# A change to a kernel

A Trainium2 kernel in raw Bass. Each change is traced through the code before it is run; then its result is given, and at the end why.

## The inputs

The reference program's inputs, by name, type and shape:

~~~text
x: float32 [8, 256, 512]
cond_2048: float32 [8, 512]
L0_cond_Wq: float32 [256, 256]
L0_cond_Wk: float32 [256, 256]
L0_cond_Wv: float32 [256, 256]
L0_cond_b: float32 [1]
L0_ffn_gate_W_packed: int32 [4096, 256]
L0_ffn_gate_scales: float32 [4096, 16]
L0_ffn_up_W_packed: int32 [4096, 256]
L0_ffn_up_scales: float32 [4096, 16]
L0_ffn_down_W_packed: int32 [512, 2048]
L0_ffn_down_scales: float32 [512, 128]
~~~

## The kernel

This version passes the check below. Parts that the changes do not touch are left out, as marked.

~~~python
from contextlib import ExitStack
import concourse.bass as bass
import numpy as np
from concourse import mybir
P = 128
B, C, T = 8, 256, 512
F = 4096
NHEAD, DH = 16, 16
CK = C // P
TT = T // P
BLOCK = 32
QUADS = NHEAD // 4
UNIT_HEADS = P // DH
HALF = 64
SLOTS = NHEAD // 2
SEED_ROW = 48
MAX_ROW = 51
STACK_ROWS = 53
SEED_Q = 1024.0
MASK_K = 32768.0
MAX_K = 16.0
SCORE_SCALE = DH ** -0.5
Y_SCALE = 64.0
W_SCALE = 64.0
I_SCALE = 64.0
CODE_SCALE = 2.0 ** 6
UNITS = F // P
GROUP = 4
CHUNKS = B * C // 512
STEPS = CHUNKS * UNITS
RING = 2 * GROUP
IN_RING = GROUP + 1
AHEAD_UNITS = 3
# ... lines 34 to 39 stand in the diff
STACK_DMAS = 10
MAX_DMAS = 2
def build(nc, x, mask, bias, wq, wk, wv, packed, scales, out):
    f32, f16, f8, u32 = mybir.dt.float32, mybir.dt.float16, mybir.dt.float8e4, mybir.dt.uint32
    ALU, ACT, AX = mybir.AluOpType, mybir.ActivationFunctionType, mybir.AxisListType
    ctx = ExitStack()
    with ctx:
        def sb(name, shape, dt):
            return ctx.enter_context(nc.sbuf_tensor(name, shape, dt))
        def ps(name, shape, dt):
            return ctx.enter_context(nc.psum_tensor(name, shape, dt))
        def sem(name):
            return ctx.enter_context(nc.semaphore(name))
# ... lines 53 to 73 stand in the diff
        v_half = wide[:, 2 * stack:2 * stack + 2 * v_words].rearrange(
            "p (u n c d) -> p u n c d", u=2, n=TT * UNIT_HEADS, c=2)
        parts = wide[:, 2 * stack + 2 * v_words:].rearrange("p (u n q) -> p u n q", u=2, q=T)
        qk = [[[parts[:, u, 2 * s + i, :] for i in range(2)] for u in range(2)] for s in range(2)]
        small = sb("small", [P, 2560], f32)
        x_in = small[:, 0:1024].rearrange("p (k t) -> p k t", k=CK)
        w_parts = [[small[:, 1024 + i * 512:1024 + (i + 1) * 512].bitcast(f16).rearrange(
            "p (e k o) -> p e k o", e=2, k=CK)[:, e] for e in range(2)] for i in range(3)]
        gelu = sb("gelu", [P, 2, T], f32)
        inter = sb("inter", [P, T], f32)
        av_sb = sb("av_sb", [P, T], f32)
        y_f = sb("y_f", [P, TT, 64], f32)
        y_rec = sb("y_rec", [P, TT, 4], f32)
        maxima = sb("maxima", [P, 2, 16], f32)
        max_rows = [sb("max_hi", [16, P], f16), sb("max_lo", [16, P], f16)]
        ident = sb("ident", [P, P], f32)
        any_key = sb("any_key", [P, B], f32)
        act_warm = sb("act_warm", [1, 1], f32)
# ... lines 92 to 98 stand in the diff
        mask_s = big[0:B, 4608:5120]
        any_b = big[0:B, 5120:5121]
        bias_b = big[0:B, 5121:5122]
        bias_s = big[0:B, 5122:5123]
        bias_hi = big[0:B, 5124:5125].bitcast(f16)[:, 0:1]
        bias_lo = big[0:B, 5125:5126]
        seed = big[0:B, 5632:5632 + 768].bitcast(f16).rearrange("b (r t) -> b r t", r=3)
        any_dram = nc.dram_tensor("any_keys", [B, 1], f32, kind="Internal").ap()
        seed_dram = nc.dram_tensor("seed_rows", [B, 3, T], f16, kind="Internal").ap()
# ... lines 108 to 117 stand in the diff
            return psum[:, 2 + r % 2 if j < LAST_SHARED else 4 + r, :]
        proj_in = [sem(f"proj_in{i}") for i in range(3)]
# ... lines 120 to 132 left out
        x_hi_s = sem("x_hi_s")
# ... lines 134 to 154 left out
        score_mm = sem("score_mm")
# ... lines 156 to 161 left out
        y_hi_s = sem("y_hi_s")
        y_lo_s = sem("y_lo_s")
        dq_in = [sem("dq_in0"), sem("dq_in1")]
        dq_step = sem("dq_step")
        w_f_s = sem("w_f_s")
        w_hi_s = sem("w_hi_s")
        w_lo_s = sem("w_lo_s")
# ... lines 169 to 174 stand in the diff
        inter_s = sem("inter_s")
        in_hi_s = sem("in_hi_s")
        in_lo_s = sem("in_lo_s")
        sum_mm = sem("sum_mm")
# ... lines 179 to 181 left out
        pool_spare = nc.gpsimd.alloc_register("pool_spare")
        block = ctx.enter_context(nc.Block())
# ... lines 184 to 205 left out
        def plan(g, first, last, shared):
            tile = AHEAD + sum(steps.split().count("m") for steps in PLAN[:g])
            for step in (SHARED_PLAN if shared else PLAN)[g].split():
# ... lines 209 to 218 left out
                if step == "m":
                    quad, at = 1 + tile // 16, tile % 16
# ... lines 221 to 242 left out
        def ffn(c):
            for u in range(UNITS * c, UNITS * (c + 1)):
                for step in ("G0", "G1", "G2", "G3", "U0", "U1", "U2", "U3"):
                    yield u, step, None
                if u >= GROUP and u % GROUP == 0:
# ... lines 248 to 259 stand in the diff
            for n, (b, g, step, _) in enumerate(steps):
                if step == "YN" and g == 0 and b >= SOLO and b % 2 == 0:
                    places = [m for m in range(n, len(steps)) if steps[m][2] == "|"]
                    ready.append(places[1] + 1)
# ... lines 264 to 269 stand in the diff
                for b, g, step, arg in span:
                    yield "attention", b, g, step, arg
# ... lines 272 to 279 left out
        def wait_from(eng, sem, value):
            if not isinstance(value, int) or value > 0:
                eng.wait_ge(sem, value)
        def wait_apart(eng, spare, sem, value):
            eng.wait_ge(sem, value)
            eng.reg_mov(spare, 0)
# ... lines 286 to 293 left out
        def load_x(sp, b):
            sp.dma_start(x_in, x[b].rearrange("(k p) t -> p k t", p=P)).then_inc(x_loaded, 16)
        def load_unit(sp, n):
            wait_from(sp, w_f_s, n - 1)
            sp.dma_start(dq_nibbles[:, n % 2, 1], packed[n]).then_inc(dq_in[n % 2], 16)
            sp.dma_start(dq_scales[:, n % 2],
                         scales[n].unsqueeze(1).broadcast_to([8, 16, WORDS])).then_inc(dq_in[n % 2], 16)
        def spill_unit(sp, n):
            sp.wait_ge(w_lo_s, n + 1)
            sp.dma_start(w_dram[n], w_ring[:, n % RING]).then_inc(w_out[n % RING], 16)
        def reload_unit(sp, n):
# ... lines 305 to 311 stand in the diff
                sp.dma_start(out[(4 * c + r) * P:(4 * c + r + 1) * P, :], acc[:, r, :]).then_inc(stored, 16)
        def load_rows(sp, c):
            wait_from(sp, stored, 64 * c)
            sp.dma_start(acc[:, :, :], x.rearrange("b (k p) t -> p (b k) t", p=P)[:, 4 * c:4 * c + 4, :]).then_inc(acc_in, 16)
# ... lines 316 to 319 left out
        def fill_half(eng, b, side, u, e):
# ... lines 321 to 328 left out
            eng.dma_start(k_stack[r + SEED_ROW:r + SEED_ROW + 3, side, slots, :],
                          seed_dram[b].unsqueeze(1).broadcast_to([3, 4, T])).then_inc(stack_in[u], 16)
        def fill_stack(sp, b, side, u, again):
            sp.wait_ge(qk_out[u], 64 * b + 64)
            if again:
                sp.wait_ge(score_mm, 32 * (b - 2) + 16 * u + 16)
# ... lines 335 to 340 left out
                    "e h (t q) -> e (h t) q", q=P), max_rows[i][:, :]).then_inc(max_in, 16)
# ... lines 342 to 348 stand in the diff
            if n >= RING:
# ... lines 350 to 360 stand in the diff
            done, nibbles = DQ_STEPS * n, dq_nibbles[:, n % 2]
            if k == 0:
                dve.wait_ge(dq_in[n % 2], 32 * (n // 2) + 32)
                nc.vector.tensor_scalar(nibbles[:, 0], nibbles[:, 1], 4, None,
# ... lines 365 to 376 stand in the diff
            load_x(sp, 0)
# ... lines 378 to 400 left out
            load_rows(sp, 0)
            for kind, b, g, step, arg in schedule():
                if kind == "ffn":
                    u, c = b, b // UNITS
# ... lines 405 to 411 stand in the diff
                            spill_unit(sp, n)
                    elif step == "U0" and c and u % UNITS == 1:
# ... lines 414 to 419 stand in the diff
                        load_x(sp, b + 2)
# ... lines 421 to 424 left out
                elif step == "G1":
# ... lines 426 to 431 stand in the diff
        def _(pool):
# ... lines 433 to 437 left out
            nc.gpsimd.memset(v_rows[:, :, :, DH:DH + 1], 1.0 / Y_SCALE).then_inc(fixed, 1)
            pool.wait_ge(fixed, 4)
            nc.gpsimd.memset(ident[:, :], 0.0).then_inc(ident_in, 1)
# ... lines 441 to 460 stand in the diff
                pool.wait_ge(av_done, kk - 2)
                wait_apart(pool, pool_spare, exp_done, 2 * kk + i + 1)
                nc.gpsimd.tensor_copy(p_half[:, half_slot(b, g, k), 0, :, i], p_new[:, i]).then_inc(p_hi_s, 1)
            def clear_v(u):
                wait_apart(pool, pool_spare, av_done, 16 * (HALVED - 1) + 8 * u + 8)
                nc.gpsimd.memset(v_slice(u)[:, :, 0, DH:32], 0.0).then_inc(v_cleared, 1)
                wait_apart(pool, pool_spare, v_cleared, u + 1)
                nc.gpsimd.memset(v_slice(u)[:, :, 0, DH:DH + 1], 1.0 / Y_SCALE).then_inc(v_summed, 1)
            x_low(0)
            def inter_low(u):
                wait_apart(pool, pool_spare, in_hi_s, u + 1)
                nc.gpsimd.tensor_tensor(in_lo[:, u % IN_RING, :], inter[:, :], in_hi[:, u % IN_RING, :],
                                        ALU.subtract).then_inc(in_lo_s, 1)
            for kind, b, g, step, arg in schedule():
                if kind == "ffn":
                    u = b
                    if step == "G1" and u:
# ... lines 478 to 483 stand in the diff
                    x_low(b + 1)
# ... lines 485 to 491 left out
        def _(act):
            def qk_part(b, side, u, first, bank):
# ... lines 494 to 499 left out
                scale = (1.0 if first else 1.0 / W_SCALE) if side else any_now[:, :]
                nc.scalar.activation(qk[side][u][0], bank, ACT.Copy, scale=scale).then_inc(qk_hi, 1)
            def v_part(b, u, first, scale):
# ... lines 503 to 505 left out
                if b >= HALVED:
                    nc.scalar.activation(v_slice(u)[:, :, 0, 0:DH],
                                         p_misc.rearrange("p (n d) -> p n d", d=DH),
                                         ACT.Copy, scale=scale).then_inc(v_hi_s, 1)
                    return
                nc.scalar.activation(v_rows[:, u, :, 0:DH], p_misc.rearrange("p (n d) -> p n d", d=DH),
                                     ACT.Copy, scale=scale).then_inc(v_ready, 1)
# ... lines 513 to 519 stand in the diff
                if not (first and g == 0):
                    act.wait_ge(max_in, 16 * MAX_DMAS * q)
                nc.scalar.activation(max_rows[0][:, :], p_misc[0:16, 0:P], ACT.Copy,
                                     scale=-1.0 / MAX_K).then_inc(max_hi_s, 1)
            act.dma_start(mask_all, mask[0].partition_broadcast(P)).then_inc(mask_in, 16)
            act.dma_start(mask_b, mask).then_inc(seed_in, 16)
            act.dma_start(bias_b, bias.partition_broadcast(B)).then_inc(seed_in, 16)
            act.wait_ge(warm_in, 1)
            nc.scalar.copy(act_warm[:, :], act_warm[:, :]).then_inc(act_own, 1)
# ... lines 529 to 544 left out
            def copy_av(q):
                act.wait_ge(av_done, 4 * q + 4)
                wait_from(act, y_t, q)
                nc.scalar.copy(av_sb[:, :], p_av).then_inc(av_out, 1)
# ... lines 549 to 555 stand in the diff
                if u >= IN_RING:
                    act.wait_ge(sum_mm, 4 * ((u - IN_RING) // GROUP + 1))
                nc.scalar.copy(in_hi[:, u % IN_RING, :], inter[:, :]).then_inc(in_hi_s, 1)
            for kind, b, g, step, arg in schedule():
                if kind == "ffn":
                    u = b
                    if step == "G0" and u:
                        inter_high(u - 1)
                    elif step == "G1" and AHEAD_UNITS <= u + AHEAD_UNITS - 1 < UNITS:
# ... lines 565 to 570 stand in the diff
                    k, i = int(step[1]), int(step[2])
                    act.wait_ge(score_mm, 8 * q + 2 * k + i + 1)
                    wait_from(act, av_done, 4 * q - 3 + k)
                    bank = score_bank(b, i)
                    if b >= HALVED:
                        n = 8 * (q - 4 * HALVED) + 2 * k + i
                        wait_from(act, p_lo_s, n - 1)
                        nc.scalar.activation(p_new[:, i], psum[:, bank:bank + 2, :], ACT.Exp,
                                             scale=SCORE_SCALE).then_inc(exp_done, 1)
                        continue
                    nc.scalar.activation(p_exp[:, k, :, i], psum[:, bank:bank + 2, :], ACT.Exp,
                                         scale=SCORE_SCALE).then_inc(exp_done, 1)
# ... lines 583 to 600 left out
        def _(dve):
# ... lines 602 to 658 left out
            for i in range(3):
                dve.wait_ge(wp_hi_s, i + 1)
                nc.vector.scalar_tensor_tensor(out=w_parts[i][1], in0=w_proj[i], scalar=W_SCALE, in1=w_parts[i][0],
                                               op0=ALU.mult, op1=ALU.subtract).then_inc(wp_lo_s, 1)
# ... lines 663 to 668 left out
            nc.vector.tensor_scalar(any_key[:, :], any_key[:, :], 1.0 / W_SCALE, None, ALU.mult).then_inc(dve_own, 1)
            dve.wait_ge(dve_own, 9)
            def inter_part(u):
# ... lines 672 to 678 stand in the diff
                dve.wait_ge(sum_mm, 4 * j + r + 1)
                if j % (UNITS // GROUP) == 0:
                    dve.wait_ge(acc_in, 16 * (j // (UNITS // GROUP)) + 16)
                else:
# ... lines 683 to 688 stand in the diff
                dve.wait_ge(av_done, kk - 2)
                slot = p_half[:, half_slot(b, g, k), :, :, i]
                nc.vector.tensor_tensor(slot[:, 1], p_new[:, i], slot[:, 0], ALU.subtract).then_inc(p_lo_s, 1)
            def v_low(b, u):
                dve.wait_ge(v_hi_s, 2 * (b - HALVED) + u + 1)
                nc.vector.scalar_tensor_tensor(out=v_slice(u)[:, :, 1, 0:DH],
                                               in0=p_misc.rearrange("p (n d) -> p n d", d=DH),
                                               scalar=1.0 / W_SCALE, in1=v_slice(u)[:, :, 0, 0:DH],
                                               op0=ALU.mult, op1=ALU.subtract).then_inc(v_ready, 1)
            late = None
            for kind, b, g, step, arg in schedule():
                if kind == "attention" and (step[0] == "S" and b >= HALVED or (b, step) == (B, "A2")):
                    if late:
                        p_low(*late)
                    late = (b, g, int(step[1]), int(step[2])) if step[0] == "S" else None
                if kind == "ffn":
                    u, n = b, b + AHEAD_UNITS
                    if step[0] == "G" and step[1] in "012" and n < UNITS:
                        decode(dve, n, int(step[1]))
                    elif step == "G3" and AHEAD_UNITS <= n - 1 < UNITS:
# ... lines 709 to 716 stand in the diff
                elif step == "m":
                    if b < SOLO:
                        reduce_maximum(*of_batch(b, arg[0]), arg[1])
                    elif arg[1] % 2:
                        reduce_pair(*of_batch(b, arg[0]), arg[1] - 1, 4)
# ... lines 722 to 734 left out
        def _(pe):
            def first_qk(side, u, bank):
                for k in range(CK):
                    last = nc.tensor.matmul(bank, w_proj[side][:, k, u * P:(u + 1) * P], x_in[:, k, :],
# ... lines 739 to 809 left out
            def product_v(b, g, k):
# ... lines 811 to 818 left out
                for e in range(2):
                    for i in range(2):
                        r = 64 * e + 32 * i
                        last = nc.tensor.matmul(p_av[r:r + 32, :], v_rows[:, *v_at(g, e, i, k), :],
                                                p_exp[:, k, e, i, :], start=(k == 0), stop=(k == TT - 1))
                last.then_inc(av_done, 1)
            def transpose_y(q):
                pe.wait_ge(av_out, q + 1)
                for t in range(TT):
                    last = nc.tensor.transpose(p_av[:, t * P:(t + 1) * P], av_sb[:, t * P:(t + 1) * P], ident[:, :])
# ... lines 829 to 838 left out
            pe.wait_ge(v_ready, 1)
            pe.wait_ge(ident_in, 2)
# ... lines 841 to 857 stand in the diff
            def gate(u, k):
                if k == 0:
                    if u % UNITS == 0:
                        pe.wait_ge(y_lo_s, 8 * (u // UNITS) + 8)
                    if u < UNITS:
                        pe.wait_ge(w_lo_s, u + 1)
# ... lines 864 to 882 stand in the diff
                    elif j < LAST_SHARED:
                        if r < 2:
                            pe.wait_ge((gelu_s, inter_s)[r], GROUP * j + GROUP + 1)
                        else:
# ... lines 887 to 905 stand in the diff
                    misc = (max_lo_s, q + 1)
                elif step[0] == "S":
                    scores(b, side, g, int(step[1]), int(step[2]))
                elif step == "m":
                    nb, ng = of_batch(b, arg[0])
# ... lines 911 to 924 left out
                elif step[0:2] in WORK and step[2] in "ab":
# ... lines 926 to 936 left out
                    else:
                        part = "QK".index(step[0])
                        project_qk(part, u, piece)
                        misc = (qk_lo, 4 * (b + 1) + 2 * u + part + 1)
def by_parity(a, axis):
    shape = a.shape
    a = a.reshape(*shape[:axis], shape[axis] // 256, 128, 2, *shape[axis + 1:])
    return a.swapaxes(axis + 1, axis + 2).reshape(shape)
def kernel(**inputs):
    import concourse.bacc as bacc
    import numpy as np
    from concourse.bass_utils import run_bass_kernel_spmd
# ... lines 949 to 957 stand in the diff
    arrays = {
        "x": by_parity(given["x"], 2),
# ... lines 960 to 976 left out
~~~

## The check

Each version is built for the chip and then run in the instruction-level simulator with its race detector on. The run must end, and the outputs must be finite and agree with the reference within bounds. A version can fail by a data race, a semaphore race, a deadlock, NaN or inf, wrong values, a read of memory that it has not written, or a refusal by the build. The simulator fills memory that was never written with NaN and refuses most reads of bytes that still belong to an earlier tile.

## Change 1, to the kernel above

~~~diff
--- before.py
+++ after.py
@@ -34,6 +34,13 @@
 LAST_CHUNK = (CHUNKS - 1) * UNITS
 LAST_SHARED = LAST_CHUNK // GROUP - 1
 SOLO = 2
+PAIRS = UNITS // 2
+PAIR_RING = 3
+BLOCKS = 7
+A11, A12, A22, S3, S4, S1, S2 = range(BLOCKS)
+B11, B21, B22, T1, T2, T3, T4 = range(BLOCKS)
+PRODUCTS = ((A11, B11), (S2, T2), (A12, B21), (S1, T1), (S3, T3), (S4, B22), (A22, T4))
+C11, C12, C21, C22 = range(4)
 HALVED = 4
 WORDS = 2 * P + 2 * P + 256
 DQ_STEPS = 3
@@ -53,21 +60,33 @@
         y_hi = sb("y_hi", [P, TT, 4 * C], f16)
         y_lo = sb("y_lo", [P, TT, 4 * C], f16)
         w_ring = sb("w_ring", [P, RING, 2, 2, WORDS], f16)
-        dq_nibbles = sb("dq_nibbles", [P, 2, 2, WORDS // 4], u32)
-        dq_scales = sb("dq_scales", [P, 2, WORDS], f32)
-        dq_size = sb("dq_size", [P, 2, WORDS // 4], u32)
-        dq_code = sb("dq_code", [P, 2, WORDS // 4], u32)
-        dq_w = sb("dq_w", [P, 2, WORDS], f32)
+        dq = sb("dq", [P, 4608], f32)
+        dq_scales = dq[:, 0:2 * WORDS].rearrange("p (n w) -> p n w", n=2)
+        dq_w = dq[:, 2 * WORDS:4 * WORDS].rearrange("p (e w) -> p e w", e=2)
+        dq_nibbles = dq[:, 4 * WORDS:5 * WORDS].bitcast(u32).rearrange("p (n e w) -> p n e w", n=2, e=2)
+        dq_size, dq_code = (dq[:, 5 * WORDS + i * WORDS // 2:5 * WORDS + (i + 1) * WORDS // 2].bitcast(u32).rearrange(
+            "p (e w) -> p e w", e=2) for i in range(2))
+        pair_w = dq[:, 0:2048].rearrange("p (u h w) -> p u h w", u=2, h=2)
+        s_sums = dq[:, 2048:3072].rearrange("p (n w) -> p n w", n=2)
+        s_half = dq[:, 3072:4096].bitcast(f16).rearrange("p (n a w) -> p n a w", n=2, a=2)
+        f_dram = nc.dram_tensor("w_whole", [UNITS, P, 2, 512], f32, kind="Internal").ap()
+        s_dram = nc.dram_tensor("w_sums", [PAIRS, P, 4, 2, 512], f16, kind="Internal").ap()
         w_dram = nc.dram_tensor("w_parts", [UNITS, P, 2, 2, WORDS], f16, kind="Internal").ap()
         big = sb("big", [P, 8192], f32)
         p_exp = big[:, :].rearrange("p (k e i q) -> p k e i q", k=TT, e=2, i=2)
         p_new = big[:, 0:2048].rearrange("p (n e q) -> p n e q", n=2, e=2)
         p_half = big[:, 2048:8192].bitcast(f16).rearrange("p (s c e i q) -> p s c e i q", s=3, c=2, e=2, i=2)
+        pair_c = big[:, 0:4096].rearrange("p (r m n t) -> p r m n t", r=2, m=2, n=4)
+        u2 = big[:, 4096:4608].rearrange("p (m t) -> p m t", m=2)
+        pair_in = [big[:, 4608 + i * 1536:6144 + i * 1536].bitcast(f16).rearrange("p (r w) -> p r w", r=PAIR_RING)
+                   for i in range(2)]
         acc = sb("acc", [P, 4, T], f32)
         stack = NHEAD * T
         wide = sb("wide", [P, 3 * stack], f16)
         q_stack = wide[:, 0:stack].rearrange("p (b s q) -> p b s q", b=2, q=T)
         k_stack = wide[:, stack:2 * stack].rearrange("p (b s q) -> p b s q", b=2, q=T)
+        fast_w = [store[:, 0:BLOCKS * 1024].rearrange("p (n a w) -> p n a w", n=BLOCKS, a=2) for store in (
+            dq[:, :].bitcast(f16), wide[:, 0:BLOCKS * 1024], wide[:, BLOCKS * 1024:2 * BLOCKS * 1024])]
         v_words = TT * NHEAD * 32
         v_rows = wide[:, 2 * stack:2 * stack + 2 * v_words].bitcast(f32).rearrange(
             "p (u n d) -> p u n d", u=2, n=TT * UNIT_HEADS)
@@ -92,7 +111,11 @@
         any_now = sb("any_now", [P, 1], f32)
         in_hi = sb("in_hi", [P, IN_RING, T], f16)
         in_lo = sb("in_lo", [P, IN_RING, T], f16)
-        x_parts = [sb("x_hi", [P, 2, T], f16), sb("x_lo", [P, 2, T], f16)]
+        x_halves = sb("x_halves", [P, 2, 2, T], f16)
+        x_parts = [x_halves[:, 0], x_halves[:, 1]]
+        t_parts = [small[:, 0:1024].bitcast(f16).rearrange("p (n t) -> p n t", n=8),
+                   x_halves[:, :].rearrange("p a k t -> p (a k t)").rearrange("p (n t) -> p n t", n=8)]
+        t_f = small[:, 1024:1536].rearrange("p (n k c) -> p n k c", n=4, k=2)
         w_proj = [big[:, 6400 + i * 512:6400 + (i + 1) * 512].rearrange("p (k o) -> p k o", k=CK) for i in range(3)]
         mask_all = big[:, 0:T]
         mask_b = big[0:B, 4096:4608]
@@ -108,10 +131,8 @@
         qk_dram = nc.dram_tensor("qk_parts", [2, 4, DH, UNIT_HEADS, T], f16, kind="Internal").ap()
         psum = ps("psum", [P, 8, 512], f32)
         p_av, p_misc = psum[:, 6, :], psum[:, 7, :]
-        def gate_bank(u):
-            return psum[:, 0 if u > LAST_CHUNK and u % 2 else 2, :]
-        def up_bank(u):
-            return psum[:, 1 if u > LAST_CHUNK and u % 2 else 3, :]
+        def part_bank(n):
+            return psum[:, n % 4, :]
         def score_bank(b, i):
             return 2 * i if b < SOLO else 0
         def out_bank(j, r):
@@ -169,6 +190,21 @@
         acc_in = sem("acc_in")
         w_out = [sem(f"w_out{i}") for i in range(RING)]
         w_in = [sem(f"w_in{i}") for i in range(RING)]
+        f_out = sem("f_out")
+        pair_w_in = sem("pair_w_in")
+        s_f_s = sem("s_f_s")
+        s_hi_s = sem("s_hi_s")
+        s_lo_s = sem("s_lo_s")
+        s_out = sem("s_out")
+        t_step = sem("t_step")
+        fast_in = [sem(f"fast_in{i}") for i in range(PAIR_RING)]
+        part_mm = sem("part_mm")
+        part_kept = sem("part_kept")
+        part_sum = sem("part_sum")
+        pair_gelu = sem("pair_gelu")
+        pair_inter = sem("pair_inter")
+        pair_hi = sem("pair_hi")
+        pair_lo = sem("pair_lo")
         gate_mm = sem("gate_mm")
         up_mm = sem("up_mm")
         gelu_s = sem("gelu_s")
@@ -248,12 +284,26 @@
                     for r in range(4):
                         for i in range(GROUP):
                             yield u, "D", (u // GROUP - 1, r, i)
-            if c == CHUNKS - 1:
-                for step in ("G0", "G1"):
-                    yield STEPS, step, None
-                for i in range(GROUP):
-                    for r in range(4):
-                        yield STEPS, "D", (STEPS // GROUP - 1, r, i)
+        def last_chunk():
+            late = []
+            for r in range(PAIRS):
+                for n in range(len(PRODUCTS)):
+                    for m in range(2):
+                        if late and (n, m) in ((0, 0), (1, 0), (2, 0)):
+                            yield r - 1, late.pop(0), None
+                        yield r, "product", (n, m)
+                late = ["gelu", "inter", "halves"]
+                if r % 2 == 0:
+                    for row in range(4):
+                        for i in range(GROUP):
+                            if i == 1 and late:
+                                yield r, late.pop(0), None
+                            yield r, "D", (LAST_SHARED + r // 2, row, i)
+            for step in late:
+                yield PAIRS - 1, step, None
+            for i in range(GROUP):
+                for row in range(4):
+                    yield PAIRS, "D", (STEPS // GROUP - 1, row, i)
         def schedule():
             steps = list(attention())
             ready = []
@@ -264,6 +314,10 @@
             for b, g, step, arg in steps[:ready[0]]:
                 yield "attention", b, g, step, arg
             for c in range(CHUNKS):
+                if c == CHUNKS - 1:
+                    for r, name, part in last_chunk():
+                        yield "fast", r, None, name, part
+                    return
                 rest = list(ffn(c))
                 span = steps[ready[c]:ready[c + 1]] if c < CHUNKS - 1 else []
                 left = sum(step == "|" for _, _, step, _ in span)
@@ -305,7 +359,67 @@
             group_free(sp, n)
             if n < UNITS + RING:
                 sp.wait_ge(w_out[n % RING], 16 * (UNITS // RING))
-            sp.dma_start(w_ring[:, n % RING], w_dram[n % UNITS]).then_inc(w_in[n % RING], 16)
+            if n < LAST_CHUNK:
+                sp.dma_start(w_ring[:, n % RING], w_dram[n % UNITS]).then_inc(w_in[n % RING], 16)
+            else:
+                sp.dma_start(w_ring[:, n % RING, :, :, 512:WORDS], w_dram[n % UNITS, :, :, :, 512:WORDS]).then_inc(
+                    w_in[n % RING], 16)
+        def spill_whole(sp, n):
+            sp.wait_ge(w_f_s, n + 1)
+            sp.dma_start(f_dram[n], dq_w[:, :, 0:512]).then_inc(f_out, 16)
+        def load_pair(sp, p):
+            if p == 0:
+                sp.wait_ge(w_lo_s, UNITS)
+            else:
+                sp.wait_ge(s_f_s, 4 * p)
+                sp.wait_ge(s_lo_s, 2 * p - 1)
+            sp.wait_ge(f_out, 16 * UNITS)
+            for i in range(2):
+                for h in range(2):
+                    sp.dma_start(pair_w[:, i, h].rearrange("p (e w) -> p e w", e=2),
+                                 f_dram[2 * p + i, :, :, 256 * h:256 * h + 256]).then_inc(pair_w_in, 16)
+        def spill_sums(sp, p, i):
+            sp.wait_ge(s_lo_s, 2 * p + i + 1)
+            sp.dma_start(s_dram[p, :, 2 * i:2 * i + 2], s_half).then_inc(s_out, 16)
+        def load_fast(sp, r):
+            if r == 0:
+                sp.wait_ge(s_f_s, 4 * PAIRS)
+            elif r < PAIR_RING:
+                sp.wait_ge(score_mm, 8 * 4 * B)
+            else:
+                sp.wait_ge(part_mm, len(PRODUCTS) * (r - PAIR_RING + 1))
+            sp.wait_ge(s_out, 32 * PAIRS)
+            slot = fast_w[r % PAIR_RING]
+            for block, n, h in ((A11, 2 * r, 0), (A12, 2 * r, 1), (A22, 2 * r + 1, 1)):
+                sp.dma_start(slot[:, block].rearrange("p a (e w) -> p (a e) w", e=2),
+                             w_dram[n, :, :, :, 256 * h:256 * h + 256].rearrange("p a e w -> p (a e) w")).then_inc(
+                                 fast_in[r % PAIR_RING], 16)
+            sp.dma_start(slot[:, S3:BLOCKS], s_dram[r]).then_inc(fast_in[r % PAIR_RING], 16)
+        def weight_sums(pool, p, n):
+            even, odd = pair_w[:, 0], pair_w[:, 1]
+            if n == 0:
+                wait_apart(pool, pool_spare, pair_w_in, 64 * p + 64)
+                nc.gpsimd.tensor_tensor(even[:, 0], even[:, 0], odd[:, 0], ALU.subtract).then_inc(s_f_s, 1)
+                wait_from(pool, s_lo_s, 2 * p)
+                wait_apart(pool, pool_spare, s_f_s, 4 * p + 1)
+                nc.gpsimd.tensor_tensor(s_sums[:, 1], odd[:, 1], even[:, 0], ALU.subtract).then_inc(s_f_s, 1)
+            else:
+                wait_apart(pool, pool_spare, s_f_s, 4 * p + 2)
+                nc.gpsimd.tensor_tensor(even[:, 1], even[:, 1], s_sums[:, 1], ALU.subtract).then_inc(s_f_s, 1)
+                nc.gpsimd.tensor_tensor(s_sums[:, 0], odd[:, 0], odd[:, 1], ALU.add).then_inc(s_f_s, 1)
+        def sums_of(i):
+            return s_sums if i else pair_w[:, 0]
+        def sums_hi(act, p, i):
+            act.wait_ge(s_f_s, 4 * p + 4)
+            wait_from(act, s_out, 16 * (2 * p + i))
+            nc.scalar.activation(s_half[:, :, 0], sums_of(i), ACT.Copy, scale=CODE_SCALE * W_SCALE).then_inc(s_hi_s, 1)
+        def sums_lo(dve, p, i):
+            dve.wait_ge(s_hi_s, 2 * p + i + 1)
+            nc.vector.scalar_tensor_tensor(out=s_half[:, :, 1], in0=sums_of(i), scalar=CODE_SCALE * W_SCALE,
+                                           in1=s_half[:, :, 0], op0=ALU.mult, op1=ALU.subtract).then_inc(s_lo_s, 1)
+        def sums_turn(u):
+            w = u - UNITS
+            return (w // 3, w % 3) if 0 <= w < 3 * PAIRS else (PAIRS, 0) if w == 3 * PAIRS else (None, None)
         def store_rows(sp, c):
             for r in range(4):
                 sp.wait_ge(acc_add, 4 * ((c + 1) * UNITS // GROUP - 1) + r + 1)
@@ -342,7 +456,8 @@
         def weight_f(pool, n):
             pool.wait_ge(dq_step, DQ_STEPS * n + DQ_STEPS)
             wait_from(pool, w_lo_s, n)
-            nc.gpsimd.tensor_tensor(dq_w[:, :, :], dq_code[:, :, :].bitcast(f8),
+            wait_from(pool, f_out, 16 * n)
+            nc.gpsimd.tensor_tensor(dq_w, dq_code.bitcast(f8),
                                     dq_scales[:, n % 2].unsqueeze(1).broadcast_to([P, 2, WORDS]),
                                     ALU.mult).then_inc(w_f_s, 1)
         def weight_hi(act, n):
@@ -350,11 +465,11 @@
                 group_free(act, n)
                 act.wait_ge(w_out[n % RING], 16 * (n // RING))
             act.wait_ge(w_f_s, n + 1)
-            nc.scalar.activation(w_ring[:, n % RING, 0], dq_w[:, :, :], ACT.Copy,
+            nc.scalar.activation(w_ring[:, n % RING, 0], dq_w, ACT.Copy,
                                  scale=CODE_SCALE * W_SCALE).then_inc(w_hi_s, 1)
         def weight_lo(dve, n):
             dve.wait_ge(w_hi_s, n + 1)
-            nc.vector.scalar_tensor_tensor(out=w_ring[:, n % RING, 1], in0=dq_w[:, :, :], scalar=CODE_SCALE * W_SCALE,
+            nc.vector.scalar_tensor_tensor(out=w_ring[:, n % RING, 1], in0=dq_w, scalar=CODE_SCALE * W_SCALE,
                                            in1=w_ring[:, n % RING, 0], op0=ALU.mult,
                                            op1=ALU.subtract).then_inc(w_lo_s, 1)
         def decode(dve, n, k):
@@ -365,12 +480,12 @@
                                         ALU.logical_shift_left).then_inc(dq_step, 1)
             elif k == 1:
                 dve.wait_ge(dq_step, done + 1)
-                nc.vector.tensor_scalar(dq_size[:, :, :], nibbles, 2, 0x1C1C1C1C, ALU.logical_shift_right,
+                nc.vector.tensor_scalar(dq_size, nibbles, 2, 0x1C1C1C1C, ALU.logical_shift_right,
                                         ALU.bitwise_and).then_inc(dq_step, 1)
             else:
                 dve.wait_ge(dq_step, done + 2)
                 wait_from(dve, w_f_s, n)
-                nc.vector.scalar_tensor_tensor(out=dq_code[:, :, :], in0=nibbles, scalar=0x80808080, in1=dq_size[:, :, :],
+                nc.vector.scalar_tensor_tensor(out=dq_code, in0=nibbles, scalar=0x80808080, in1=dq_size,
                                                op0=ALU.bitwise_and, op1=ALU.bitwise_or).then_inc(dq_step, 1)
         @block.sync
         def _(sp):
@@ -405,7 +520,7 @@
                     if step == "G0" and u < STEPS:
                         if u + AHEAD_UNITS + 1 < UNITS:
                             load_unit(sp, u + AHEAD_UNITS + 1)
-                        if UNITS <= u + GROUP - 1 < STEPS:
+                        if UNITS <= u + GROUP - 1 < LAST_CHUNK + GROUP:
                             reload_unit(sp, u + GROUP - 1)
                     elif step == "U2" and u + AHEAD_UNITS - 1 < UNITS:
                         for n in range(0 if u == 0 else u + AHEAD_UNITS - 1, u + AHEAD_UNITS):
@@ -414,6 +529,29 @@
                         store_rows(sp, c - 1)
                     elif step == "G2" and c and u % UNITS == 2:
                         load_rows(sp, c)
+                    elif step == "U3" and u + AHEAD_UNITS < UNITS:
+                        spill_whole(sp, u + AHEAD_UNITS)
+                    elif step == "G1" and u == LAST_CHUNK - 8:
+                        load_fast(sp, 0)
+                    elif step == "G1" and sums_turn(u)[1] == 0 and sums_turn(u)[0] < PAIRS:
+                        load_pair(sp, sums_turn(u)[0])
+                    elif step == "G3" and sums_turn(u)[1] == 0 and sums_turn(u)[0] > 0:
+                        spill_sums(sp, sums_turn(u)[0] - 1, 1)
+                    elif step == "G3" and sums_turn(u)[1] == 2:
+                        spill_sums(sp, sums_turn(u)[0], 0)
+                elif kind == "fast":
+                    if (b, step, arg) == (0, "product", (0, 0)):
+                        reload_unit(sp, LAST_CHUNK + GROUP - 1)
+                        for r in (1, 2):
+                            load_fast(sp, r)
+                    elif step == "product" and arg == (0, 0) and PAIR_RING <= b + 2 < PAIRS and b > 0:
+                        load_fast(sp, b + 2)
+                    if step == "product" and arg == (1, 0) and 2 * b + 4 < UNITS:
+                        for n in (2 * b + 4, 2 * b + 5):
+                            reload_unit(sp, LAST_CHUNK + n)
+                    if step == "product" and arg == (0, 1) and b == 1:
+                        store_rows(sp, CHUNKS - 2)
+                        load_rows(sp, CHUNKS - 1)
                 elif step == "X":
                     if b + 2 < B:
                         sp.wait_ge(x_lo_s, b + 2)
@@ -426,6 +564,8 @@
                     fill_stack(sp, b + 1, 1 - b % 2, 1, b > 0)
                 elif step in ("L2", "L3") and b < SOLO:
                     load_unit(sp, int(step[1]))
+                elif step in ("h0", "h1", "h2") and b < SOLO:
+                    spill_whole(sp, int(step[1]))
             store_rows(sp, CHUNKS - 1)
             sp.wait_ge(stored, 64 * CHUNKS)
         @block.gpsimd
@@ -441,20 +581,49 @@
             pool.wait_ge(ident_in, 1)
             nc.gpsimd.affine_select(out=ident[:, :], in_=ident[:, :], compare_op=ALU.not_equal, fill=1.0, base=0,
                                     pattern=[[-1, P]], channel_multiplier=1).then_inc(ident_in, 1)
+            def quad_of(y, g):
+                return y[:, :, g // 2 * P:g // 2 * P + P].rearrange(
+                    "p t (e l c) -> p t e l c", e=2, l=2)[:, :, :, g % 2, :]
             def split_y(b, g):
                 q = 4 * b + g
-                hi, lo = (y[:, :, b % 4 * C + g // 2 * P:b % 4 * C + g // 2 * P + P].rearrange(
-                    "p t (e l c) -> p t e l c", e=2, l=2)[:, :, :, g % 2, :] for y in (y_hi, y_lo))
-                f = y_f[:, :, :].rearrange("p t (e c) -> p t e c", e=2)
                 if b >= 4:
                     pool.wait_ge(up_mm, UNITS * (b // 2 - 1))
                 wait_apart(pool, pool_spare, y_norm, q + 1)
+                if b == B - 1:
+                    split_sums(q, g)
+                    return
+                hi, lo = (quad_of(y[:, :, b % 4 * C:b % 4 * C + C], g) for y in (y_hi, y_lo))
+                f = y_f[:, :, :].rearrange("p t (e c) -> p t e c", e=2)
                 nc.gpsimd.tensor_copy(hi, f).then_inc(y_hi_s, 1)
                 wait_apart(pool, pool_spare, y_hi_s, q + 1)
                 nc.gpsimd.tensor_tensor(lo, f, hi, ALU.subtract).then_inc(y_lo_s, 1)
+            def split_sums(q, g):
+                done = 8 * g
+                f12, f22 = (y_f[:, i:i + 2].rearrange("p t (e c) -> p t e c", e=2) for i in (0, 2))
+                t = [t_f[:, i].rearrange("p t (e c) -> p t e c", e=2) for i in range(4)]
+                b11, b21, b22 = ([quad_of(y[:, k:k + 2, n * C:n * C + C], g) for y in (y_hi, y_lo)]
+                                 for k, n in ((0, 2), (2, 2), (2, 3)))
+                sums = t_f.rearrange("p n k (e c) -> p (n k) e c", e=2)
+                t_hi, t_lo = (quad_of(part, g) for part in t_parts)
+                nc.gpsimd.tensor_tensor(t[0], f12, b11[0], ALU.subtract).then_inc(t_step, 1)
+                nc.gpsimd.tensor_tensor(t[2], f22, f12, ALU.subtract).then_inc(t_step, 1)
+                wait_apart(pool, pool_spare, t_step, done + 1)
+                nc.gpsimd.tensor_tensor(t[0], t[0], b11[1], ALU.subtract).then_inc(t_step, 1)
+                nc.gpsimd.tensor_copy(b22[0], f22).then_inc(t_step, 1)
+                wait_apart(pool, pool_spare, t_step, done + 3)
+                nc.gpsimd.tensor_tensor(t[1], f22, t[0], ALU.subtract).then_inc(t_step, 1)
+                wait_apart(pool, pool_spare, t_step, done + 5)
+                nc.gpsimd.tensor_tensor(t[3], b21[0], t[1], ALU.subtract).then_inc(t_step, 1)
+                nc.gpsimd.tensor_tensor(b22[1], f22, b22[0], ALU.subtract).then_inc(t_step, 1)
+                wait_apart(pool, pool_spare, t_step, done + 6)
+                nc.gpsimd.tensor_tensor(t[3], t[3], b21[1], ALU.add).then_inc(t_step, 1)
+                wait_apart(pool, pool_spare, t_step, done + 8)
+                nc.gpsimd.tensor_copy(t_hi, sums).then_inc(y_hi_s, 1)
+                wait_apart(pool, pool_spare, y_hi_s, q + 1)
+                nc.gpsimd.tensor_tensor(t_lo, sums, t_hi, ALU.subtract).then_inc(y_lo_s, 1)
             def x_low(b):
                 pool.wait_ge(x_hi_s, b + 1)
-                nc.gpsimd.tensor_tensor(x_parts[1][:, :, :], x_in, x_parts[0][:, :, :],
+                nc.gpsimd.tensor_tensor(x_parts[1], x_in, x_parts[0],
                                         ALU.subtract).then_inc(x_lo_s, 1)
             def p_high(b, g, k, i):
                 kk = 4 * (4 * b + g) + k
@@ -478,6 +647,15 @@
                         inter_low(u - 1)
                     elif step == "U0" and u + AHEAD_UNITS < UNITS:
                         weight_f(pool, u + AHEAD_UNITS)
+                    elif step in ("G2", "U2") and sums_turn(u)[1] == 1:
+                        weight_sums(pool, sums_turn(u)[0], step == "U2")
+                elif kind == "fast":
+                    if (b, step, arg) == (0, "product", (1, 0)):
+                        inter_low(LAST_CHUNK - 1)
+                    elif step == "halves":
+                        wait_apart(pool, pool_spare, pair_hi, b + 1)
+                        nc.gpsimd.tensor_tensor(pair_in[1][:, b % PAIR_RING], pair_c[:, b % 2, 1].rearrange("p n t -> p (n t)"),
+                                                pair_in[0][:, b % PAIR_RING], ALU.subtract).then_inc(pair_lo, 1)
                 elif step == "YN":
                     split_y(*((b, g - 1) if g else (b - 1, 3)))
                 elif step == "XH":
@@ -513,7 +691,7 @@
             def x_high(b):
                 act.wait_ge(x_loaded, 16 * b + 16)
                 wait_from(act, v_proj, 2 * b)
-                nc.scalar.copy(x_parts[0][:, :, :], x_in).then_inc(x_hi_s, 1)
+                nc.scalar.copy(x_parts[0], x_in).then_inc(x_hi_s, 1)
             def max_part(b, g, first):
                 q = 4 * b + g
                 act.wait_ge(max_t, q + 1)
@@ -549,7 +727,7 @@
             def gelu_part(u):
                 act.wait_ge(gate_mm, u + 1)
                 wait_from(act, inter_s, u - 1)
-                nc.scalar.activation(gelu[:, u % 2, :], gate_bank(u), ACT.Gelu_apprx_tanh,
+                nc.scalar.activation(gelu[:, u % 2, :], psum[:, 2, :], ACT.Gelu_apprx_tanh,
                                      scale=1.0 / (Y_SCALE * W_SCALE)).then_inc(gelu_s, 1)
             def inter_high(u):
                 act.wait_ge(inter_s, u + 1)
@@ -565,6 +743,29 @@
                         weight_hi(act, u + AHEAD_UNITS - 1)
                     elif step == "G3":
                         gelu_part(u)
+                    elif step == "G2" and sums_turn(u)[1] == 2:
+                        sums_hi(act, sums_turn(u)[0], 0)
+                    elif step == "U3" and sums_turn(u)[1] == 2:
+                        sums_hi(act, sums_turn(u)[0], 1)
+                    continue
+                if kind == "fast":
+                    c = pair_c[:, b % 2]
+                    if (b, step, arg) == (0, "product", (0, 0)):
+                        inter_high(LAST_CHUNK - 1)
+                    elif step == "product" and arg == (0, 1):
+                        act.wait_ge(part_mm, len(PRODUCTS) * b + 1)
+                        wait_from(act, pair_lo, b - 1)
+                        nc.scalar.copy(c[:, :, C11], part_bank(len(PRODUCTS) * b).rearrange(
+                            "p (m t) -> p m t", m=2)).then_inc(part_kept, 1)
+                    elif step == "gelu":
+                        act.wait_ge(part_sum, len(PRODUCTS) * b + len(PRODUCTS))
+                        nc.scalar.activation(c[:, 0], c[:, 0], ACT.Gelu_apprx_tanh,
+                                             scale=1.0 / (Y_SCALE * W_SCALE)).then_inc(pair_gelu, 1)
+                    elif step == "halves":
+                        act.wait_ge(pair_inter, b + 1)
+                        if b >= PAIR_RING:
+                            act.wait_ge(sum_mm, 4 * (LAST_SHARED + 1 + (b - PAIR_RING) // 2 + 1))
+                        nc.scalar.copy(pair_in[0][:, b % PAIR_RING], c[:, 1].rearrange("p n t -> p (n t)")).then_inc(pair_hi, 1)
                     continue
                 q, first = 4 * b + g, b == 0
                 if step[0] == "S":
@@ -672,7 +873,7 @@
                 dve.wait_ge(gelu_s, u + 1)
                 dve.wait_ge(up_mm, u + 1)
                 wait_from(dve, in_lo_s, u)
-                nc.vector.scalar_tensor_tensor(out=inter[:, :], in0=up_bank(u),
+                nc.vector.scalar_tensor_tensor(out=inter[:, :], in0=psum[:, 3, :],
                                                scalar=I_SCALE / (Y_SCALE * W_SCALE),
                                                in1=gelu[:, u % 2, :], op0=ALU.mult, op1=ALU.mult).then_inc(inter_s, 1)
             def add_rows(j, r):
@@ -683,6 +884,20 @@
                     dve.wait_ge(acc_add, 4 * (j - 1) + r + 1)
                 nc.vector.scalar_tensor_tensor(out=acc[:, r, :], in0=out_bank(j, r), scalar=1.0 / (I_SCALE * W_SCALE),
                                                in1=acc[:, r, :], op0=ALU.mult, op1=ALU.add).then_inc(acc_add, 1)
+            def sum_part(r, n):
+                c, at = pair_c[:, r % 2], len(PRODUCTS) * r
+                bank = part_bank(at + n).rearrange("p (m t) -> p m t", m=2)
+                dve.wait_ge(part_mm, at + n + 1)
+                if n == 1:
+                    dve.wait_ge(part_kept, r + 1)
+                    wait_from(dve, part_sum, at)
+                    nc.vector.tensor_tensor(u2, bank, c[:, :, C11], ALU.add).then_inc(part_sum, 1)
+                    return
+                dve.wait_ge(part_sum, at + {2: 1, 3: 2, 4: 3, 5: 5, 6: 6}[n])
+                if n == 4:
+                    nc.vector.tensor_tensor(c[:, :, C21], bank, u2, ALU.add).then_inc(part_sum, 1)
+                dst, src = {2: (C11, C11), 3: (C12, None), 4: (C22, C12), 5: (C12, C12), 6: (C21, C21)}[n]
+                nc.vector.tensor_tensor(c[:, :, dst], bank, u2 if src is None else c[:, :, src], ALU.add).then_inc(part_sum, 1)
             def p_low(b, g, k, i):
                 kk = 4 * (4 * b + g) + k
                 dve.wait_ge(p_hi_s, 2 * (kk - 16 * HALVED) + i + 1)
@@ -709,8 +924,22 @@
                         weight_lo(dve, n - 1)
                     elif step == "U3":
                         inter_part(u)
+                    elif step == "U0" and sums_turn(u)[1] == 2:
+                        sums_lo(dve, sums_turn(u)[0], 0)
+                    elif step == "G3" and sums_turn(u)[1] == 0 and sums_turn(u)[0] > 0:
+                        sums_lo(dve, sums_turn(u)[0] - 1, 1)
                     elif step == "D" and arg[2] == GROUP - 1:
                         add_rows(arg[0], arg[1])
+                elif kind == "fast":
+                    if step == "D" and arg[2] == GROUP - 1:
+                        add_rows(arg[0], arg[1])
+                    elif step == "product" and arg[0] and arg[1]:
+                        sum_part(b, arg[0])
+                    elif step == "inter":
+                        c = pair_c[:, b % 2]
+                        dve.wait_ge(pair_gelu, b + 1)
+                        nc.vector.scalar_tensor_tensor(out=c[:, 1], in0=c[:, 1], scalar=I_SCALE / (Y_SCALE * W_SCALE),
+                                                       in1=c[:, 0], op0=ALU.mult, op1=ALU.mult).then_inc(pair_inter, 1)
                 elif step == "any":
                     if b < B - 1:
                         nc.vector.tensor_copy(any_now[:, :], any_key[:, b + 1:b + 2]).then_inc(any_set, 1)
@@ -841,17 +1070,15 @@
             transpose_maxima(0, 0)
             for n in range(AHEAD):
                 early_tile(1, n)
-            def three_products(dst, u, cols, k):
+            def three_products(dst, u, m, k):
                 w, c = w_ring[:, u % RING], u // UNITS % 2
-                cols = slice(cols + k // 2 * P, cols + k // 2 * P + P)
+                cols = slice((k // 2 * 2 + m) * P, (k // 2 * 2 + m) * P + P)
                 hi, lo = (y[:, k, 512 * c:512 * c + 512] for y in (y_hi, y_lo))
                 nc.tensor.matmul(dst, w[:, 0, k % 2, cols], hi, start=(k == 0), stop=False)
                 nc.tensor.matmul(dst, w[:, 0, k % 2, cols], lo, start=False, stop=False)
                 return nc.tensor.matmul(dst, w[:, 1, k % 2, cols], hi, start=False, stop=(k == TT - 1))
             def wait_bank(u, used, freed):
-                if u > LAST_CHUNK:
-                    wait_from(pe, freed, u - 1)
-                elif u > GROUP and u % GROUP == 1:
+                if u > GROUP and u % GROUP == 1:
                     pe.wait_ge(acc_add, 4 * (u // GROUP - 1) + used + 3)
                 else:
                     wait_from(pe, freed, u)
@@ -864,19 +1091,22 @@
                     else:
                         pe.wait_ge(w_in[u % RING], 16 * (u // RING - UNITS // RING) + 16)
                     wait_bank(u, 0, gelu_s)
-                last = three_products(gate_bank(u), u, 0, k)
+                last = three_products(psum[:, 2, :], u, 0, k)
                 if k == TT - 1:
                     last.then_inc(gate_mm, 1)
             def up(u, k):
                 if k == 0:
                     wait_bank(u, 1, inter_s)
-                last = three_products(up_bank(u), u, 2 * P, k)
+                last = three_products(psum[:, 3, :], u, 1, k)
                 if k == TT - 1:
                     last.then_inc(up_mm, 1)
             def down(j, r, i):
                 u = GROUP * j + i
-                if r == 0:
+                if r == 0 and j <= LAST_SHARED:
                     pe.wait_ge(in_lo_s, u + 1)
+                elif r == 0:
+                    pe.wait_ge(w_in[u % RING], 16 * (u // RING - UNITS // RING) + 16)
+                    pe.wait_ge(pair_lo, (u - LAST_CHUNK) // 2 + 1)
                 if i == 0:
                     if j > LAST_SHARED:
                         pe.wait_ge(acc_add, 4 * (j - 1) + r + 1)
@@ -887,19 +1117,58 @@
                             pe.wait_ge(acc_add, 4 * j + r - 1)
                 slot = u % RING - u % 2
                 w_hi, w_lo = (w_ring[:, slot:slot + 2, p, u % 2, 4 * P:4 * P + 256] for p in range(2))
-                dst, rows, s = out_bank(j, r), slice(r * P, (r + 1) * P), u % IN_RING
-                nc.tensor.matmul(dst, in_hi[:, s, rows], w_hi, start=(i == 0), stop=False)
-                nc.tensor.matmul(dst, in_hi[:, s, rows], w_lo, start=False, stop=False)
-                last = nc.tensor.matmul(dst, in_lo[:, s, rows], w_hi, start=False, stop=(i == GROUP - 1))
+                dst, rows = out_bank(j, r), slice(r * P, (r + 1) * P)
+                if j <= LAST_SHARED:
+                    v_hi, v_lo = (v[:, u % IN_RING, rows] for v in (in_hi, in_lo))
+                else:
+                    n = (u - LAST_CHUNK) // 2 % PAIR_RING
+                    v_hi, v_lo = (v[:, n, T * (u % 2):T * (u % 2) + T][:, rows] for v in pair_in)
+                nc.tensor.matmul(dst, v_hi, w_hi, start=(i == 0), stop=False)
+                nc.tensor.matmul(dst, v_hi, w_lo, start=False, stop=False)
+                last = nc.tensor.matmul(dst, v_lo, w_hi, start=False, stop=(i == GROUP - 1))
                 if i == GROUP - 1:
                     last.then_inc(sum_mm, 1)
+            def product(r, n, m):
+                t = len(PRODUCTS) * r + n
+                if m == 0:
+                    if n == 0:
+                        pe.wait_ge(fast_in[r % PAIR_RING], 64 * (r // PAIR_RING) + 64)
+                    if t < 2:
+                        pe.wait_ge(y_lo_s, 4 * B)
+                    elif t < 4:
+                        pe.wait_ge((gelu_s, inter_s)[t - 2], LAST_CHUNK)
+                    elif (t - 4) % len(PRODUCTS) == 0:
+                        pe.wait_ge(part_kept, (t - 4) // len(PRODUCTS) + 1)
+                    else:
+                        q, k = divmod(t - 4, len(PRODUCTS))
+                        pe.wait_ge(part_sum, len(PRODUCTS) * q + {1: 1, 2: 2, 3: 3, 4: 5, 5: 6, 6: 7}[k])
+                block, moving = PRODUCTS[n]
+                dst = part_bank(t)[:, C * m:C * m + C]
+                for k in range(2):
+                    w = [fast_w[r % PAIR_RING][:, block, a, (2 * k + m) * P:(2 * k + m + 1) * P] for a in range(2)]
+                    if moving >= T1:
+                        y = [part[:, 2 * (moving - T1) + k] for part in t_parts]
+                    else:
+                        col = (3 if moving == B22 else 2) * C
+                        y = [part[:, k + (0 if moving == B11 else 2), col:col + C] for part in (y_hi, y_lo)]
+                    nc.tensor.matmul(dst, w[0], y[0], start=(k == 0), stop=False)
+                    nc.tensor.matmul(dst, w[0], y[1], start=False, stop=False)
+                    last = nc.tensor.matmul(dst, w[1], y[0], start=False, stop=(k == 1))
+                if m == 1:
+                    last.then_inc(part_mm, 1)
             misc = None
             for kind, b, g, step, arg in schedule():
                 if kind == "ffn":
                     if step == "D":
                         down(*arg)
-                    elif b < STEPS:
+                    else:
                         (gate if step[0] == "G" else up)(b, int(step[1]))
+                    continue
+                if kind == "fast":
+                    if step == "D":
+                        down(*arg)
+                    elif step == "product":
+                        product(b, *arg)
                     continue
                 q, side = 4 * b + g, b % 2
                 if step == "any":
@@ -949,9 +1218,9 @@
     given = {k: np.asarray(v) for k, v in inputs.items()}
     def ffn_units(gate, up, down):
         r = gate.shape[0] // 2
-        g, u = (a.reshape(2, r, F // P, P).transpose(2, 1, 0, 3).reshape(F // P, r, 2 * P) for a in (gate, up))
+        gu = np.stack([a.reshape(2, r, F // P, P).transpose(2, 1, 0, 3) for a in (gate, up)], axis=3).reshape(F // P, r, 4 * P)
         d = down.reshape(F // 256, r, 2, 256).transpose(0, 2, 1, 3).reshape(F // P, r, 256)
-        return np.ascontiguousarray(np.concatenate([g, u, d], axis=2))
+        return np.ascontiguousarray(np.concatenate([gu, d], axis=2))
     gate_w, up_w = (by_parity(given[f"L0_ffn_{n}_W_packed"], 0).T for n in ("gate", "up"))
     gate_s, up_s = (by_parity(given[f"L0_ffn_{n}_scales"], 0).T for n in ("gate", "up"))
     down_w, down_s = (by_parity(given[f"L0_ffn_down_{n}"], 0).T for n in ("W_packed", "scales"))
~~~

### Trace

1. The diff, in order.
   - Constants add PAIRS=16, PAIR_RING=3 and a seven-product scheme.
   - The dq buffers become views of `dq` (4608 f32), with `pair_w`, `s_sums` and `s_half` over them.
   - `big` gains `pair_c`, `u2` and `pair_in`; `wide` and `dq` gain `fast_w`; `small` and `x_halves` gain `t_parts` and `t_f`.
   - Gate and up banks are fixed at 2 and 3, and `part_bank` rotates over 0..3.
   - Fifteen semaphore names are new.
   - `last_chunk` replaces the last ffn chunk.
   - `reload_unit` loads only columns 512:768 from LAST_CHUNK=96 on.
   - `spill_whole`, `load_pair`, `spill_sums`, `load_fast` and the weight sums are new.
   - `split_sums` handles batch 7.
   - ACT, DVE and PE gain fast branches, and `down` gets other waits and operands. Host packing interleaves gate and up.

2. `dq` views. With WORDS=768: scales 0:1536, w 1536:3072, nibbles 3072:3840, size 3840:4224, code 4224:4608. They are disjoint, and the total is unchanged. `pair_w` (0:2048), `s_sums` (to 3072) and `s_half` (to 4096) reuse them. `load_pair(0)` waits `w_lo_s` ≥ 32 and `f_out` ≥ 512, which puts the last decode, weight and spill behind it.

3. Can `f_out` be filled by the wrong spill? `spill_whole(n)` waits `w_f_s` n+1, and `weight_f(n)` waits `f_out` 16n, so only one spill is in flight. For n≥3 the spill sits at U3 and the next `weight_f` at the following U0. Units 0..2 spill at "h0".."h2", whose place in the plan is left out; nothing is concluded from it.

4. Weight sums, first trip p=0. `even[:,0]` becomes A11−A21=S3, `s_sums[:,1]`=A22−S3=S2, `even[:,1]`=A12−S2=S4, `s_sums[:,0]`=A21+A22=S1. `s_dram` order is S3,S4,S1,S2, matching block indices 3..6. `load_pair(p)` waits `s_f_s` 4p and `s_lo_s` 2p−1, so `pair_w` is free. `s_sums` waits `s_lo_s` 2p. `sums_hi` waits `s_out` 16(2p+i). At the last trip, `spill_sums(15,1)` falls at u=80, and `load_fast(0)` at u=88 waits `s_out` 512 = 32 spills × 16. These counts agree.

5. `fast_w` reuse. Slot 0 is dq words 0:3584, free after step 4's waits. Slots 1 and 2 cover `wide` 0:14336, inside the stacks (16384), and wait `score_mm` 256 = 8×32. For r=3 the wait is `part_mm` 7, the end of pair 0. `fast_in` adds 64 per pair, and the PE waits 64·(r//3)+64. No overwrite is left open.

6. Batch 7 sums. t0=B12−B11=T1, t1=B22−T1=T2, t2=B22−B12=T3, t3=B21−T2=T4. Eight `t_step` increments per g match `done = 8 * g`. `t_f` and `t_parts` lie over projection operands; `y_norm` 29 comes after batch 7's first attention products, though the exact projection placement is left out. PE takes `y_lo_s` 32 before any product.

7. Product algebra. U2=P1+P6 is `u2`; C11 adds P2; C12=U2+P5; n=4 writes C21=U2+P7 and C22=P7+C12; C12 adds P3; C21 adds A22·T4. `part_sum` reaches 1,2,3,5,6,7, the very values waited. Each DVE add has only one PSUM input, which the Trainium skill's PSUM page permits.

8. Banks. Products t=0,1 take banks 0,1 after `y_lo_s`; t=2,3 take banks 2,3 after `gelu_s` and `inter_s` 96. From t=4 each waits for the reader of t−4. Down group 23 uses banks 4..7. No two engines meet on a bank here.

9. `pair_c[r%2]`: the C11 copy waits `pair_lo` r−1, so pair r−2 is finished. `pair_in` for b=3 waits `sum_mm` 100, the end of group 24, which used pairs 0 and 1. Both rings hold.

10. The `down` weights. The old path reached `down` after `gate` had waited `w_in` for all four units of the group. The last chunk has no `gate`. The substitute is, per i at r=0, `pe.wait_ge(w_in[u % RING], 16 * (u // RING - UNITS // RING) + 16)`. Question: does that cover everything read? The operand is `w_ring[:, slot:slot + 2, p, u % 2, 4 * P:4 * P + 256]` with `slot = u % RING - u % 2`. For u=96, slot=0, so slots 0 and 1 are both read: units 96 and 97. The PE has waited only `w_in[0]` ≥ 16·(12−4)+16=144.

11. Is unit 97's reload covered elsewhere? `reload_unit(97)` increments `w_in[1]`. Row 0 runs i=0 before i=1, and `w_in[1]` is waited only at i=1, after the three matmuls of i=0 have been issued. The other waits there are `acc_add` ≥ 93, from DVE, and `pair_lo` ≥ 1, which comes from Pool, behind ACT and DVE; none of the printed lines on them waits `w_in`. SP does not wait `w_in` in the printed lines either. A middle trip: group 25, u=100 reads slots 4 and 5 with only `w_in[4]` waited, and u=102 reads 6 and 7 before `w_in[7]` is waited. The last group, u=124, reads slots 4 and 5 likewise.

12. Could the DMA queue supply the order? Later SP DMAs (`load_fast(1)`, `load_fast(2)`) are waited by products 1 and 2 before group 24. The Trainium skill's page on DMA says completion is not FIFO per issuing engine, and a later DMA's semaphore says nothing about an earlier one's remaining engines. So `fast_in` does not order the `w_in[1]` transfer. In time the reload is probably long landed, so values would be right, but nothing orders the write before the read.

13. Does SP hang in the fast part? It reloads 104 at b=2 after `load_fast(4)`, and group 24 comes at the end of r=2 needing `pair_lo` 2, which pair 1 supplies during r=2's products. Reload 99 needs group 22, already issued at u=92. No cycle appears.

14. Weighing: arithmetic, banks and rings close. What remains is step 10: at row 0, each even-u `down` of the last chunk reads the odd neighbour's freshly reloaded slot without its semaphore. It is present on every schedule, and a detector built on semaphore order should report it as a data race at group 24. The doubt is whether the detector credits the queue's order through `fast_in`.

Verdict before the run: it fails with a data race (chance of passing: 22 in 100).

### Result

The version failed with a data race.

~~~text
RaceCondition: Single-core race (core 0)
READ(w_ring) without proper synchronization with prior op WRITE(w_ring) that updates w_in7 to 192, but this READ only waited on w_in7 >= 176. The prior op is SDMA packets on HWDGE queue of SP (qSPDynamicHW) engines 0,1,2,3,4,5,6,7,8,9,10,11,12,13,14,15 (#632 on engine 0).
Prior Instruction I-1082 :  SP DMACopy wait:S[sum_mm]>=120 out=[dt.float16@w_ring_set+22016:[[24576, 128], [768, 4], [1, 256]]] in=[dt.float16@w_parts_set+12190208:[[768, 512], [1, 1], [1, 256]]] queue=qSPDynamicHW mode=Copy oob_is_err=True cce_op=AluOpType.bypass single_packet=False ant_dge_precooked=False  update:S[w_in7]+=16
Current Instruction I-17315 :  PE Matmult wait:S[pair_lo]>=16 out=[dt.float32@psum_set+2048:[[4096, 128], [1, 512]]] in=[dt.float16@w_ring_set+18944:[[24576, 128], [3072, 2], [1, 256]], dt.float16@big_set+9216:[[16384, 128], [1, 128]]] start_tensor_calc=False stop_tensor_calc=False tile_size=(128, 128) tile_position=(0, 0) 
~~~

## Trying a fix

Steps 10 and 11 found this. The current read, at 18944 with two slots of 3072 and `pair_lo` 16, is u=126. The prior write, at 22016, is unit 127's reload, which raises `w_in7` to 192; PE had waited only 176. Both slots need their semaphore at the even unit.

~~~diff
--- before.py
+++ after.py
@@ -1106,5 +1106,7 @@
                     pe.wait_ge(in_lo_s, u + 1)
                 elif r == 0:
-                    pe.wait_ge(w_in[u % RING], 16 * (u // RING - UNITS // RING) + 16)
+                    if u % 2 == 0:
+                        for n in (u, u + 1):
+                            pe.wait_ge(w_in[n % RING], 16 * (n // RING - UNITS // RING) + 16)
                     pe.wait_ge(pair_lo, (u - LAST_CHUNK) // 2 + 1)
                 if i == 0:
~~~

At each even unit row 0 now waits for both reloads, and every odd unit and later row follows it on PE. For u=126 the counts are `w_in[6]` and `w_in[7]` at 192. No cycle arises: both reloads of a pair wait for the same earlier group, and the next reload of either slot waits for this one. Space is unchanged. The report came in the last group, so little remains unchecked except the output values. Chance of passing: 86 in 100.

The patched version passed the check.

The run confirms the order at every even unit of the last chunk; the patched version was not run on a chip. The patch cures the fault and keeps the whole change. The added wait guards bytes that row 0 of the even unit reads itself, so no overlap that the code may use is given up. The printed lines show no other place to mend: up to group 23, `gate` still waits before `down`.

## Why change 1 failed

The deciding rule comes from the message and the Trainium skill's DMA page: data is known landed once its completion semaphore is full, and at u=126 PE had waited neither that nor any later transfer on the queue. Before the change `gate` waited `w_in` for every reloaded unit (u ≥ 32), odd ones included. On a chip unit 119's bytes could be read, though the transfer has likely landed by then; not run.

The trace in hindsight. The verdict before the run was right; steps 10 and 11 decided it, by reading both slots against one wait. Step 12 is false: "`fast_in` does not order the `w_in[1]` transfer". The skill's warning concerns a later k = 1 DMA; these span 128 partitions, so likely k = 16, and each engine's strongly ordered increment lands after that engine's earlier writes. Step 14 is false: "a data race at group 24". The message names the last group. Its closing doubt, queue order credited through `fast_in`, is likely settled as yes: reloads 126 and 127 are issued at b=13, after `load_fast(15)`, the last one, while step 11's u=124 has its neighbour 125 reloaded at b=12, before it. Steps 3 and 6 left unseen plan lines open.

To carry over. When a stage that waited on every ring slot is removed, compare the slots each remaining read spans with the semaphores waited before it. Check the last trips separately, where no later transfer's wait covers the reload.
